# A change to a kernel

A Trainium2 kernel in raw Bass. Each change is traced through the code before it is run; then its result is given, and at the end why.

## The inputs

From the reference program:

~~~python
kernel_name = 'mk_conv_preact_d1_conv_nchw256_r2_d849b3'
_drawn_inputs = setup_inputs
def setup_inputs(seed: int=0):
    np.random.seed(seed)
    _w = jnp.asarray
    def _rec_inputs():
        import jax
        import jax.numpy as jnp
        _gk = jax.random.key(seed)
        x = -0.0002091 + 1 * jax.random.normal(jax.random.fold_in(_gk, 1), (32, 128, 56, 56), jnp.float32)
        return x
    x = _rec_inputs()
    def _L0_conv_setup():
        import jax, jax.numpy as jnp
        import numpy as np
        THRESHOLD = 0.05
        def _quantize(weight, Wp, Wn):
            max_val = jnp.max(jnp.abs(weight))
            safe_max = jnp.where(max_val > 0, max_val, jnp.ones_like(max_val))
            w_norm = jnp.where(max_val > 0, weight / safe_max, weight)
            delta = THRESHOLD * jnp.max(jnp.abs(w_norm))
            tern = jnp.where(w_norm > delta, 1.0, jnp.where(w_norm < -delta, -1.0, 0.0)).astype(weight.dtype)
            wq = jnp.where(tern > 0, Wp[0] * tern, jnp.where(tern < 0, Wn[0] * tern, tern))
            return wq
        key = jax.random.key(seed)
        k1, k2, k3 = jax.random.split(key, 3)
        x = jax.random.normal(k1, (32, 128, 56, 56), dtype=jnp.float32)
        weight = jax.random.normal(k2, (128, 128, 3, 3), dtype=jnp.float32) * 0.05
        bias = jax.random.normal(k3, (128,), dtype=jnp.float32) * 0.01
        Wp = jnp.ones((1,), dtype=jnp.float32)
        Wn = jnp.ones((1,), dtype=jnp.float32)
        return {'x': x, 'weight': weight, 'bias': bias, 'Wp': Wp, 'Wn': Wn}
    _L0_conv_all = _L0_conv_setup()
    _L0_conv_in = {k: v for k, v in _L0_conv_all.items() if k in ('weight', 'bias', 'Wp', 'Wn')}
    del _L0_conv_all
    return {'x': x, 'L0_conv_weight': _L0_conv_in['weight'], 'L0_conv_bias': _L0_conv_in['bias'], 'L0_conv_Wp': _L0_conv_in['Wp'], 'L0_conv_Wn': _L0_conv_in['Wn']}
def setup_inputs(seed=0):
    import zlib
    import numpy as np
    out = dict(_drawn_inputs(seed))
    spreads = {}
    factors = {'L0_conv_bias': 174.019}
    for name, (base, spread) in spreads.items():
        noise = np.random.default_rng([zlib.crc32(name.encode()), seed]).standard_normal(out[name].shape)
        drawn = base * np.exp(spread * noise) if base else spread * noise
        out[name] = jnp.asarray(drawn.astype(out[name].dtype))
    for name, factor in factors.items():
        out[name] = (out[name] * factor).astype(out[name].dtype)
    return out
~~~

## The kernel

This version passes the check below. Parts that the changes do not touch are left out, as marked.

~~~python
from contextlib import ExitStack
import concourse.bass as bass
from concourse import mybir
P = 128
GROUPS = 32
EPS = 1e-5
THRESHOLD = 0.05
NORM_SCALE = 256.0
X_BUFS = 4
HALVES = 2
C, D, A, B = range(4)
EVEN, ODD = range(2)
BANKS = 4
VAR_COL, MEAN_COL = 510, 511
HI, LO = range(2)
PSUM_BANK = 512
WARM_UP = 6
TURNS = (0.5, -0.5, -1.0)
ALU = mybir.AluOpType
ACT = mybir.ActivationFunctionType
F16 = mybir.dt.float16
F32 = mybir.dt.float32
I32 = mybir.dt.int32
AX_X = mybir.AxisListType.X
def conv_preact_kernel(nc, x, weight, bias, wp, wn, out):
    N_IMG, CH, H, W = x.shape
    TAPS = 3
    PAIRS = H // 2
    ROWS = PAIRS // HALVES
    COLS = ROWS * W
    BANK_ROWS = PAIRS // BANKS
    BANK_COLS = BANK_ROWS * W
    GROUP_N = CH // GROUPS * H * W
# ... lines 34 to 38 left out
    with ExitStack() as ctx:
        def sb(name, shape, dt=F32):
            return ctx.enter_context(nc.sbuf_tensor(name, shape, dt))
        def sem(name):
            return ctx.enter_context(nc.semaphore(name))
        x_sb = [sb(f"x{b}", [P, H, W]) for b in range(X_BUFS)]
        plane = [sb(f"plane{j}", [P, PAIRS, W]) for j in range(4)]
        parts = sb("parts", [P, 2, 4, 2, PAIRS, W], F16)
        c_sb = sb("c_sb", [P, BANKS, BANK_ROWS, W])
        d_sb = sb("d_sb", [P, BANKS, BANK_ROWS, W])
        y_sb = [sb(f"y{b}", [P, H, W]) for b in range(X_BUFS)]
        junk = sb("junk", [P, H * W], F16)
        w_raw = y_sb[1][:].rearrange("p h w -> p (h w)")[:, 0:P * TAPS * TAPS]
# ... lines 52 to 54 left out
        turn = sb("turn", [P, len(TURNS), P], F16)
        ident = sb("ident", [P, P])
        group_mean = sb("group_mean", [P, P])
        w_absmax = sb("w_absmax", [P, 1])
        w_max = sb("w_max", [P, 1])
        w_consts = sb("w_consts", [P, 8])
        bias_sb = sb("bias_sb", [P, 1])
        wp_sb = sb("wp_sb", [P, 1])
        wn_sb = sb("wn_sb", [P, 1])
        equal = sb("equal", [P, 1])
# ... lines 65 to 68 left out
        sums = sb("sums", [P, X_BUFS, 2])
        first_sum = sb("first_sum", [P, 1])
        negmean = sb("negmean", [P, X_BUFS])
        neg2mean = sb("neg2mean", [P, X_BUFS])
# ... lines 73 to 76 left out
        norm_scale = sb("norm_scale", [P, X_BUFS])
        even_ps = ctx.enter_context(nc.psum_tensor("even_rows", [P, BANKS * PSUM_BANK], F32))
        odd_ps = ctx.enter_context(nc.psum_tensor("odd_rows", [P, BANKS * PSUM_BANK], F32))
        STATS_BANK = (BANKS - 1) * PSUM_BANK
# ... lines 81 to 85 left out
        x_loaded = [sem(f"x_loaded{b}") for b in range(X_BUFS)]
# ... lines 87 to 96 left out
        half_x_loaded = sem("half_x_loaded")
        half_hi_ready = sem("half_hi_ready")
        half_lo_ready = sem("half_lo_ready")
        w_step = sem("w_step")
# ... lines 101 to 103 left out
        w_ternary = sem("w_ternary")
        w_turned = sem("w_turned")
        w_ready = sem("w_ready")
        sum_ready = sem("sum_ready")
        mean_summed = sem("mean_summed")
        negmean_ready = sem("negmean_ready")
        sumsq_ready = sem("sumsq_ready")
        var_summed = sem("var_summed")
        var_ready = sem("var_ready")
# ... lines 113 to 117 left out
        plane_ready = [sem(f"plane_ready{j}") for j in range(4)]
        hi_ready = [sem(f"hi_ready{j}") for j in range(4)]
        lo_ready = [sem(f"lo_ready{j}") for j in range(4)]
# ... lines 121 to 130 left out
        def wait(eng, s, value):
            if not (isinstance(value, int) and value <= 0):
                eng.wait_ge(s, value)
# ... lines 134 to 139 left out
            def count(self, per=1, plus=0):
                return self.q * (per * X_BUFS) + (self.j * per + plus)
            def half(self, h, per=1, plus=0):
                return self.count(HALVES * per, h * per + plus)
        def slots(p, eng, emit, ahead=3):
            q0 = p * N_IMG // X_BUFS
            def edge_slot(k):
                emit(*[Image(q0, k + d) if 0 <= k + d < N_IMG else None for d in range(-1, ahead)])
# ... lines 148 to 155 left out
        def turned_ps(j):
            ps, bank = {C: (even_ps, 0), D: (even_ps, 1), A: (odd_ps, 1), B: (odd_ps, 2)}[j]
            return ps[:, bank * PSUM_BANK:bank * PSUM_BANK + TAPS * P]
        def b_slice(img):
            return slice(img.buf, img.buf + 1)
        def part(img, j, which):
            return parts[:, img.pair, j, which]
        def half_rows(t, h):
            return t[:, h * ROWS:(h + 1) * ROWS, :]
        def rows_of(t, h, odd):
            return t[:].rearrange("p (b r o) w -> p b r o w", b=BANKS, o=2)[:, 2 * h:2 * h + 2, :, odd, :]
# ... lines 167 to 206 left out
                def emit(prev, now, nxt, far, third, fourth):
                    if nxt and not now:
                        for img in (nxt, far, third, fourth):
                            if img.buf != nxt.buf or img is nxt:
                                if p == 0 and img is far:
                                    sp.wait_ge(w_loaded, 16)
                                load(img, 0, first=img is nxt)
                                load(img, 1, first=img is nxt)
                    if now and fourth:
                        x_free(fourth)
                        load(fourth, 0)
                        load(fourth, 1)
                    if prev and now:
                        store(prev, 0)
                        store(prev, 1, by_vector=p == 0 and not nxt)
                    elif prev:
                        store_last(prev)
                    if p and now and nxt and not far:
                        load_last_output(nxt)
# ... lines 226 to 239 left out
        def _(pool):
# ... lines 241 to 254 left out
                nc.gpsimd.affine_select(out=turn[:, i], in_=turn[:, i], compare_op=ALU.not_equal, fill=by, base=0,
                                        pattern=[[-1, P]], channel_multiplier=1).then_inc(consts_ready, 1)
            def run(p):
                def difference_b(img):
                    pool.wait_ge(x_loaded[img.buf], img.turn * 32 + 32)
                    wait(pool, lo_ready[B], img.count())
                    pool.wait_ge(lo_ready[C], img.count(plus=1))
                    even = x_sb[img.buf][:, 0:H:2, :]
                    nc.gpsimd.tensor_tensor(plane[B][:, 0:PAIRS - 1, :], even[:, 0:PAIRS - 1, :], even[:, 1:, :],
                                            ALU.subtract).then_inc(plane_ready[B], 1)
                def add_residual(img, h):
                    written = img.half(h, 1, 1)
                    if not isinstance(written, int):
                        written = pool.to_reg(written)
                    pool.wait_ge(consts_ready, 2 + len(TURNS))
                    pool.wait_ge(even_done, written)
                    pool.wait_ge(odd_done, written)
                    y = y_sb[img.buf][:, 2 * ROWS * h:2 * ROWS * (h + 1), :].rearrange("p h w -> p (h w)")
                    of = (out_dram if p else x_dram)[img.count(plus=-p * N_IMG)][:, h * 2 * COLS:(h + 1) * 2 * COLS]
                    pool.dma_start(y, of, accum_op=ALU.add).then_inc(residual_added[img.buf][h], 16)
                def emit(prev, now, nxt, far):
                    if now and nxt:
                        difference_b(nxt)
                    if now and nxt:
                        add_residual(now, 0)
                        if far or p:
                            add_residual(now, 1)
                slots(p, pool, emit)
# ... lines 283 to 287 left out
        def _(act):
# ... lines 289 to 294 left out
            def run(p):
                def copy_c(img):
                    if p == 0:
                        act.wait_ge(scale_ready, 1)
                        act.wait_ge(bias_loaded, 16)
                    act.wait_ge(product_done[C], img.half(HALVES - 1, 1, 1))
                    wait(act, odd_done, img.half(0))
                    nc.scalar.activation(c_sb[:], product_ps(EVEN), ACT.Identity, bias=(no_bias if p else bias_sb)[:, 0:1],
                                         scale=out_scale[:, p, 0:1]).then_inc(c_ready, 1)
                def copy_d(img):
                    act.wait_ge(product_done[D], img.half(HALVES - 1, 1, 1))
                    wait(act, even_done, img.half(0))
                    nc.scalar.activation(d_sb[:], product_ps(ODD), ACT.Identity, bias=(no_bias if p else bias_sb)[:, 0:1],
                                         scale=out_scale[:, p, 1:2]).then_inc(d_ready, 1)
                def make_hi(img, j):
                    act.wait_ge(scale_of_x_ready, img.count(plus=1))
                    act.wait_ge(plane_ready[j], img.count(plus=1))
                    if j in (A, B):
                        act.wait_ge(edges_ready, img.count(plus=1))
                    wait(act, product_done[j], img.count(HALVES, -HALVES))
                    nc.scalar.activation(part(img, j, HI), plane[j][:], ACT.Copy,
                                         scale=norm_scale[:, b_slice(img)]).then_inc(hi_ready[j], 1)
                def sum_x(img):
                    act.wait_ge(x_loaded[img.buf], img.turn * 32 + 32)
                    wait(act, sumsq_ready, img.count())
                    nc.scalar.activation(junk[:], x_sb[img.buf][:].rearrange("p h w -> p (h w)"), ACT.Copy,
                                         accum_out=sums[:, img.buf, 1:2]).then_inc(sum_ready, 1)
                def sum_first_x(img):
                    act.wait_ge(half_x_loaded, 16 * (p + 1))
                    wait(act, sumsq_ready, img.count())
                    halves = [x_sb[img.buf][:, 2 * ROWS * h:2 * ROWS * (h + 1), :].rearrange("p h w -> p (h w)")
                              for h in range(HALVES)]
                    nc.scalar.activation(junk[:, 0:2 * COLS], halves[0], ACT.Copy,
                                         accum_out=first_sum[:]).then_inc(x_loaded[img.buf], 16)
                    act.wait_ge(x_loaded[img.buf], img.turn * 32 + 32)
                    nc.scalar.activation(junk[:, 2 * COLS:4 * COLS], halves[1], ACT.Copy,
                                         accum_out=sums[:, img.buf, 1:2]).then_inc(sum_ready, 1)
                def make_first_hi(img):
                    act.wait_ge(scale_of_x_ready, img.count(plus=1))
                    act.wait_ge(plane_ready[C], img.count(plus=1))
                    wait(act, product_done[C], img.count(HALVES, -HALVES))
                    for h, ready in ((0, half_hi_ready), (1, hi_ready[C])):
                        nc.scalar.activation(half_rows(part(img, C, HI), h), half_rows(plane[C], h), ACT.Copy,
                                             scale=norm_scale[:, b_slice(img)]).then_inc(ready, 1)
                def take_mean(img):
                    act.wait_ge(mean_summed, img.count(plus=1))
                    b = b_slice(img)
                    nc.scalar.activation(neg2mean[:, b], mean_ps, ACT.Copy, scale=2.0)
                    nc.scalar.activation(negmean[:, b], mean_ps, ACT.Copy).then_inc(negmean_ready, 1)
                def edges(img):
                    act.wait_ge(negmean_ready, img.count(plus=1))
                    for j in (A, B):
                        wait(act, lo_ready[j], img.count())
                    xs, bias = x_sb[img.buf], negmean[:, b_slice(img)]
                    nc.scalar.activation(plane[A][:, 0, :], xs[:, 1, :], ACT.Identity, bias=bias)
                    nc.scalar.activation(plane[B][:, PAIRS - 1, :], xs[:, H - 2, :], ACT.Identity,
                                         bias=bias).then_inc(edges_ready, 1)
                def sum_squares(img):
                    act.wait_ge(negmean_ready, img.count(plus=1))
                    act.wait_ge(sum_ready, img.count(plus=1))
                    nc.scalar.activation(junk[:], x_sb[img.buf][:].rearrange("p h w -> p (h w)"), ACT.Square,
                                         bias=negmean[:, b_slice(img)],
                                         accum_out=sums[:, img.buf, 0:1]).then_inc(sumsq_ready, 1)
                def root(img):
                    act.wait_ge(var_ready, img.count(plus=1))
                    nc.scalar.activation(std[:, b_slice(img)], neg_var[:, b_slice(img)], ACT.Sqrt,
                                         scale=-1.0).then_inc(std_ready, 1)
                def emit(prev, now, nxt, far):
                    first_slot, second_slot = not now and not prev, now and not prev
                    if first_slot:
                        sum_first_x(nxt)
                        take_mean(nxt)
                        sum_squares(nxt)
                        edges(nxt)
                        root(nxt)
                        sum_x(far)
                        make_first_hi(nxt)
                        make_hi(nxt, D)
                    if second_slot:
                        take_mean(nxt)
                        sum_squares(nxt)
                        make_hi(now, A)
                        copy_c(now)
                        make_hi(now, B)
                        root(nxt)
                        copy_d(now)
                        make_hi(nxt, C)
                        sum_x(far)
                    elif now:
                        third_slot = prev.j == 0 and prev.q == p * N_IMG // X_BUFS
                        if third_slot:
                            copy_c(now)
                        make_hi(now, A)
                        make_hi(now, B)
                        if nxt:
                            root(nxt)
                        if not third_slot:
                            copy_c(now)
                        if far:
                            sum_x(far)
                        copy_d(now)
                        if nxt:
                            make_hi(nxt, C)
                    if now:
                        if far:
                            take_mean(far)
                        if nxt:
                            make_hi(nxt, D)
                        if far:
                            sum_squares(far)
                        if nxt:
                            edges(nxt)
                slots(p, act, emit)
            run(0)
# ... lines 409 to 415 left out
        def _(dve):
            nc.vector.memset(no_bias[:], 0.0).then_inc(zero_ready, 1)
            steps = [0]
            def step(ins):
                steps[0] += 1
                ins.then_inc(w_step, 1)
                dve.wait_ge(w_step, steps[0])
            pos = w_pos[:].rearrange("p c h w -> p (c h w)")
            neg = w_neg[:].rearrange("p c h w -> p (c h w)")
            col = [w_consts[:, i:i + 1] for i in range(6)]
            def local_max():
                dve.wait_ge(w_loaded, 16)
                nc.vector.tensor_reduce(w_absmax[:], w_raw, AX_X, ALU.max,
                                        apply_absolute_value=True).then_inc(w_max_local, 1)
            def ternary_weights():
                dve.wait_ge(w_max_turned, 1)
                step(nc.vector.tensor_reduce(w_max[:], w_max_ps, AX_X, ALU.max))
                step(nc.vector.tensor_scalar(col[0], w_max[:], 0.0, None, ALU.is_equal))
                step(nc.vector.tensor_tensor(col[1], w_max[:], col[0], ALU.add))
                step(nc.vector.reciprocal(col[2], col[1]))
                nc.vector.tensor_scalar(w_raw, w_raw, col[2], None, ALU.mult)
                step(nc.vector.tensor_scalar(col[3], w_max[:], col[2], THRESHOLD, ALU.mult, ALU.mult))
                step(nc.vector.tensor_scalar(col[4], col[3], -1.0, None, ALU.mult))
                dve.wait_ge(scalars_loaded, 32)
                step(nc.vector.tensor_tensor(equal[:], wp_sb[:], wn_sb[:], ALU.is_equal))
                step(nc.vector.tensor_scalar(neg, w_raw, col[4], equal[:], ALU.is_lt, ALU.mult))
                nc.vector.scalar_tensor_tensor(pos, w_raw, col[3], neg, ALU.is_gt, ALU.subtract).then_inc(w_ternary, 1)
            def negative_weights():
                dve.wait_ge(w_loaded, 32)
                dve.wait_ge(w_ternary, 1)
                nc.vector.tensor_scalar(neg, w_raw, col[2], col[4], ALU.mult, ALU.is_lt).then_inc(w_ternary, 1)
            def output_scales():
                nc.vector.tensor_tensor(differ[:], wp_sb[0:1, :], wn_sb[0:1, :], ALU.not_equal).then_inc(flag_ready, 1)
                nc.vector.tensor_scalar(out_scale[:, 0, 0:1], wp_sb[:], 1.0 / NORM_SCALE, None, ALU.mult)
                nc.vector.tensor_scalar(out_scale[:, 0, 1:2], wp_sb[:], -1.0 / NORM_SCALE, None, ALU.mult)
                nc.vector.tensor_scalar(out_scale[:, 1, 0:1], wn_sb[:], -1.0 / NORM_SCALE, None, ALU.mult)
                nc.vector.tensor_scalar(out_scale[:, 1, 1:2], wn_sb[:], 1.0 / NORM_SCALE, None, ALU.mult).then_inc(scale_ready, 1)
            def run(p):
                def turned_weights(js):
                    for j in js:
                        wait(dve, product_done[j], p * N_IMG * HALVES)
                        dve.wait_ge(w_turned, 4 * p + j + 1)
                        nc.vector.tensor_copy(w_lhsT[:, j].rearrange("p k c -> p (k c)"), turned_ps(j)).then_inc(w_ready, 1)
                def plane_free(img, j):
                    dve.wait_ge(x_loaded[img.buf], img.turn * 32 + 32)
                    wait(dve, lo_ready[j], img.count())
                def make_c(img):
                    dve.wait_ge(negmean_ready, img.count(plus=1))
                    plane_free(img, C)
                    xs = x_sb[img.buf]
                    nc.vector.scalar_tensor_tensor(plane[C][:], xs[:, 0:H:2, :], neg2mean[:, b_slice(img)],
                                                   xs[:, 1:H:2, :], ALU.add, ALU.add).then_inc(plane_ready[C], 1)
                def make_d(img):
                    plane_free(img, D)
                    xs = x_sb[img.buf]
                    nc.vector.tensor_tensor(plane[D][:], xs[:, 1:H:2, :], xs[:, 0:H:2, :],
                                            ALU.subtract).then_inc(plane_ready[D], 1)
                def make_a(img):
                    plane_free(img, A)
                    odd = x_sb[img.buf][:, 1:H:2, :]
                    nc.vector.tensor_tensor(plane[A][:, 1:, :], odd[:, 1:, :], odd[:, 0:PAIRS - 1, :],
                                            ALU.subtract).then_inc(plane_ready[A], 1)
                def make_first_b(img):
                    plane_free(img, B)
                    even = x_sb[img.buf][:, 0:H:2, :]
                    nc.vector.tensor_tensor(plane[B][:, 0:PAIRS - 1, :], even[:, 0:PAIRS - 1, :], even[:, 1:, :],
                                            ALU.subtract).then_inc(plane_ready[B], 1)
                def variance(img):
                    dve.wait_ge(var_summed, img.count(plus=1))
                    by = (NORM_SCALE / 2) ** -2
                    nc.vector.tensor_scalar(neg_var[:, b_slice(img)], var_ps, by, -EPS * by,
                                            ALU.mult, ALU.add).then_inc(var_ready, 1)
                def first_rstd(img):
                    b = b_slice(img)
                    dve.wait_ge(std_ready, img.count(plus=1))
                    nc.vector.reciprocal(rstd0[:, b], std[:, b]).then_inc(rstd_ready, 1)
                def newton_factor(img):
                    b = b_slice(img)
                    dve.wait_ge(rstd_ready, img.count(plus=1))
                    nc.vector.tensor_scalar(newton[:, b], rstd0[:, b], rstd0[:, b], neg_var[:, b],
                                            ALU.mult, ALU.mult).then_inc(newton_ready, 1)
                def scale_of_x(img):
                    b = b_slice(img)
                    dve.wait_ge(newton_ready, img.count(plus=1))
                    nc.vector.tensor_scalar(norm_scale[:, b], newton[:, b], 3.0, rstd0[:, b],
                                            ALU.add, ALU.mult).then_inc(scale_of_x_ready, 1)
                def make_lo(img, j):
                    dve.wait_ge(hi_ready[j], img.count(plus=1))
                    nc.vector.scalar_tensor_tensor(part(img, j, LO), plane[j][:], norm_scale[:, b_slice(img)],
                                                   part(img, j, HI), ALU.mult, ALU.subtract).then_inc(lo_ready[j], 1)
                def make_first_lo(img):
                    for h, hi, lo in ((0, half_hi_ready, half_lo_ready), (1, hi_ready[C], lo_ready[C])):
                        dve.wait_ge(hi, p + 1 if h == 0 else img.count(plus=1))
                        nc.vector.scalar_tensor_tensor(half_rows(part(img, C, LO), h), half_rows(plane[C], h),
                                                       norm_scale[:, b_slice(img)], half_rows(part(img, C, HI), h),
                                                       ALU.mult, ALU.subtract).then_inc(lo, 1)
                def output_rows(img, h, odd):
                    prod, other, ready, done = ((A, d_sb, d_ready, even_done), (B, c_sb, c_ready, odd_done))[odd]
                    dve.wait_ge(product_done[prod], img.half(h, 1, 1))
                    dve.wait_ge(ready, img.count(plus=1))
                    wait(dve, y_stored[img.buf][h], img.turn * 16)
                    nc.vector.scalar_tensor_tensor(rows_of(y_sb[img.buf], h, odd), product_ps(odd, 2 * h, 2 * h + 2),
                                                   out_scale[:, p, 0:1], other[:, 2 * h:2 * h + 2],
                                                   ALU.mult, ALU.add).then_inc(done, 1)
# ... lines 520 to 543 left out
                def emit(prev, now, nxt, far):
                    first_slot, second_slot = not now and not prev, now and not prev
                    if first_slot:
                        if p == 0:
                            local_max()
                        make_d(nxt)
                        if p == 0:
                            ternary_weights()
                        variance(nxt)
                        make_c(nxt)
                        first_rstd(nxt)
                        newton_factor(nxt)
                        scale_of_x(nxt)
                        turned_weights((C, D))
                        make_first_lo(nxt)
                    if second_slot:
                        turned_weights((A, B))
                        make_lo(now, D)
                        make_a(now)
                        make_first_b(now)
                        variance(nxt)
                        if p == 0:
                            output_scales()
                        make_lo(now, A)
                        make_c(nxt)
                        first_rstd(nxt)
                        newton_factor(nxt)
                        scale_of_x(nxt)
                        make_lo(now, B)
                        make_d(nxt)
                        make_lo(nxt, C)
                    elif now:
                        third_slot = prev.j == 0 and prev.q == p * N_IMG // X_BUFS
                        make_lo(now, D)
                        if third_slot:
                            make_a(now)
                        if nxt:
                            variance(nxt)
                        make_lo(now, A)
                        if nxt:
                            first_rstd(nxt)
                            make_c(nxt)
                            newton_factor(nxt)
                            make_d(nxt)
                            scale_of_x(nxt)
# ... lines 589 to 612 left out
        def _(pe):
            def run(p):
                def turn_max():
                    pe.wait_ge(w_max_local, 1)
                    nc.tensor.transpose(w_max_ps, w_absmax[:].broadcast_to([P, P]), ident[:]).then_inc(w_max_turned, 1)
                def turn_weights():
                    pe.wait_ge(w_ternary, p + 1)
                    taps = {C: ((0, 0), (1, 0), (2, 0)), D: ((0, 1), (1, 0), (2, 1)), A: ((0, 2),), B: ((2, 2),)}
                    for j in range(4):
                        for kw in range(TAPS):
                            for n, (kh, t) in enumerate(taps[j]):
                                ins = nc.tensor.matmul(turned_ps(j)[:, kw * P:(kw + 1) * P],
                                                       (w_neg if p else w_pos)[:, :, kh, kw], turn[:, t],
                                                       start=n == 0, stop=n == len(taps[j]) - 1)
                        ins.then_inc(w_turned, 1)
                def warm_up():
                    for _ in range(WARM_UP):
                        nc.tensor.matmul(odd_ps[:, 0:TAPS * P], turn[:, 0],
                                         turn[:].rearrange("p k c -> p (k c)"), start=True, stop=True)
                def sum_first_mean(img):
                    pe.wait_ge(sum_ready, img.count(plus=1))
                    nc.tensor.matmul(mean_ps, group_mean[:], first_sum[:], start=True, stop=False)
                    nc.tensor.matmul(mean_ps, group_mean[:], sums[:, img.buf, 1:2], start=False,
                                     stop=True).then_inc(mean_summed, 1)
                def sum_mean(img, start):
                    pe.wait_ge(sum_ready, img.count(plus=1))
                    nc.tensor.matmul(mean_ps, group_mean[:], sums[:, img.buf, 1:2], start=start, stop=True,
                                     skip_group_check=not start).then_inc(mean_summed, 1)
                def sum_var(img, start):
                    pe.wait_ge(sumsq_ready, img.count(plus=1))
                    nc.tensor.matmul(var_ps, group_mean[:], sums[:, img.buf, 0:1], start=start, stop=True,
                                     skip_group_check=not start).then_inc(var_summed, 1)
                def multiply(img, prod, b, done=None):
                    odd = prod in (D, B)
                    for kw, which in ((1, HI), (0, HI), (0, LO), (2, HI), (2, LO), (1, LO)):
                        to, of = max(1 - kw, 0), max(kw - 1, 0)
                        n = W - abs(kw - 1)
                        ins = nc.tensor.matmul(product_ps(odd, b, b + 1)[:, 0, :, to:to + n], w_lhsT[:, prod, kw, :],
                                               part(img, prod, which)[:, b * BANK_ROWS:(b + 1) * BANK_ROWS, of:of + n],
                                               start=(kw, which) == (1, HI) and prod in (C, D), stop=(kw, which) == (1, LO),
                                               skip_group_check=prod in (A, B))
                    if b % 2:
                        ins.then_inc(product_done[prod], 1)
                    elif done:
                        ins.then_inc(done, 1)
                def emit(prev, now, nxt, far):
                    first_slot, second_slot = not now and not prev, now and not prev
                    if first_slot:
                        wait(pe, odd_done, nxt.half(0))
                        wait(pe, even_done, nxt.half(0))
                        if p == 0:
                            turn_max()
                        sum_first_mean(nxt)
                        pe.wait_ge(negmean_ready, nxt.count(plus=1))
                        sum_var(nxt, start=True)
                        turn_weights()
                        warm_up()
                        pe.wait_ge(var_ready, nxt.count(plus=1))
                        sum_mean(far, start=True)
                    if second_slot:
                        pe.wait_ge(w_ready, 4 * p + 2)
                    if now:
                        if second_slot:
                            pe.wait_ge(half_lo_ready, p + 1)
                        else:
                            pe.wait_ge(lo_ready[C], now.count(plus=1))
                        wait(pe, even_done, now.half(0, 1, -1))
                        multiply(now, C, 0)
                        multiply(now, C, 1)
                        if second_slot:
                            pe.wait_ge(lo_ready[C], now.count(plus=1))
                        wait(pe, even_done, now.half(0))
                        multiply(now, C, 2)
                        multiply(now, C, 3)
                        wait(pe, odd_done, now.half(0))
                        if nxt and not second_slot:
                            sum_var(nxt, start=True)
                        pe.wait_ge(lo_ready[D], now.count(plus=1))
                        if second_slot:
                            pe.wait_ge(w_ready, 4 * p + 4)
                        multiply(now, D, 0)
                        multiply(now, D, 1)
                        if second_slot:
                            pe.wait_ge(negmean_ready, nxt.count(plus=1))
                            sum_var(nxt, start=True)
                        multiply(now, D, 2)
                        if nxt:
                            pe.wait_ge(var_ready, nxt.count(plus=1))
                        multiply(now, D, 3)
                        pe.wait_ge(lo_ready[A], now.count(plus=1))
                        pe.wait_ge(c_ready, now.count(plus=1))
                        for b in range(BANKS):
                            multiply(now, A, b)
                        pe.wait_ge(lo_ready[B], now.count(plus=1))
                        pe.wait_ge(d_ready, now.count(plus=1))
                        if far and not second_slot:
                            sum_mean(far, start=False)
                        multiply(now, B, 0)
                        multiply(now, B, 1)
                        multiply(now, B, 2, done=None if nxt else last_bank_done)
                        if second_slot:
                            sum_mean(far, start=False)
                        if far:
                            pe.wait_ge(negmean_ready, far.count(plus=1))
                        multiply(now, B, 3)
                slots(p, pe, emit)
# ... lines 719 to 723 left out
_INS = ['x', 'L0_conv_weight', 'L0_conv_bias', 'L0_conv_Wp', 'L0_conv_Wn']
def kernel(**inputs):
# ... lines 726 to 731 left out
    for name in _INS:
        a = _np.ascontiguousarray(inputs[name])
        arrays[f"in_{name}_dram"] = a
        args.append(nc.dram_tensor(f"in_{name}_dram", a.shape, _mybir.dt.from_np(a.dtype), kind="ExternalInput").ap())
    shape = inputs['x'].shape
    args.append(nc.dram_tensor("out_0_dram", shape, _mybir.dt.float32, kind="ExternalOutput").ap())
# ... lines 738 to 741 left out
~~~

## The check

Each version is built for the chip and then run in the instruction-level simulator with its race detector on. The run must end, and the outputs must be finite and agree with the reference within bounds. A version can fail by a data race, a semaphore race, a deadlock, NaN or inf, wrong values, a read of memory that it has not written, or a refusal by the build. The simulator fills memory that was never written with NaN and refuses most reads of bytes that still belong to an earlier tile. The race detector takes semaphore waits and drains, with what follows from them, as order. Queue order serves between TensorE's matmuls and transposes, except in the row-tile case below; on another engine it does not order a compute instruction's write after an earlier compute instruction's read, whatever the distance. It also counts as data races, when nothing orders them, two engines on one PSUM bank and 32-partition quadrant, reads included; two matmuls from different row tiles of one tiling mode into one bank and quadrant; and two Pool instructions in which different Q7 cores both read or both write the same 16 partitions, the cores being counted from each operand's start partition. A wait on an engine's compute instruction covers its earlier compute instructions. Most reads of SBUF or PSUM bytes last written under another tensor's name are refused, padding included.

## Change 1, to the kernel above

~~~diff
--- before.py
+++ after.py
@@ -43,6 +43,7 @@
             return ctx.enter_context(nc.semaphore(name))
         x_sb = [sb(f"x{b}", [P, H, W]) for b in range(X_BUFS)]
         plane = [sb(f"plane{j}", [P, PAIRS, W]) for j in range(4)]
+        other_c = sb("other_c", [P, PAIRS, W])
         parts = sb("parts", [P, 2, 4, 2, PAIRS, W], F16)
         c_sb = sb("c_sb", [P, BANKS, BANK_ROWS, W])
         d_sb = sb("d_sb", [P, BANKS, BANK_ROWS, W])
@@ -57,7 +58,8 @@
         group_mean = sb("group_mean", [P, P])
         w_absmax = sb("w_absmax", [P, 1])
         w_max = sb("w_max", [P, 1])
-        w_consts = sb("w_consts", [P, 8])
+        above = sb("above", [P, 1])
+        below = sb("below", [P, 1])
         bias_sb = sb("bias_sb", [P, 1])
         wp_sb = sb("wp_sb", [P, 1])
         wn_sb = sb("wn_sb", [P, 1])
@@ -156,6 +158,8 @@
         def turned_ps(j):
             ps, bank = {C: (even_ps, 0), D: (even_ps, 1), A: (odd_ps, 1), B: (odd_ps, 2)}[j]
             return ps[:, bank * PSUM_BANK:bank * PSUM_BANK + TAPS * P]
+        def plane_of(img, j):
+            return other_c if j == C and img.pair else plane[j]
         def b_slice(img):
             return slice(img.buf, img.buf + 1)
         def part(img, j, which):
@@ -255,10 +259,13 @@
                 nc.gpsimd.affine_select(out=turn[:, i], in_=turn[:, i], compare_op=ALU.not_equal, fill=by, base=0,
                                         pattern=[[-1, P]], channel_multiplier=1).then_inc(consts_ready, 1)
             def run(p):
-                def difference_b(img):
+                def difference_b(img, first=False):
                     pool.wait_ge(x_loaded[img.buf], img.turn * 32 + 32)
                     wait(pool, lo_ready[B], img.count())
-                    pool.wait_ge(lo_ready[C], img.count(plus=1))
+                    if first:
+                        pool.wait_ge(w_ternary, p + 1)
+                    else:
+                        pool.wait_ge(lo_ready[C], img.count(plus=1))
                     even = x_sb[img.buf][:, 0:H:2, :]
                     nc.gpsimd.tensor_tensor(plane[B][:, 0:PAIRS - 1, :], even[:, 0:PAIRS - 1, :], even[:, 1:, :],
                                             ALU.subtract).then_inc(plane_ready[B], 1)
@@ -273,8 +280,8 @@
                     of = (out_dram if p else x_dram)[img.count(plus=-p * N_IMG)][:, h * 2 * COLS:(h + 1) * 2 * COLS]
                     pool.dma_start(y, of, accum_op=ALU.add).then_inc(residual_added[img.buf][h], 16)
                 def emit(prev, now, nxt, far):
-                    if now and nxt:
-                        difference_b(nxt)
+                    if nxt:
+                        difference_b(nxt, first=not now)
                     if now and nxt:
                         add_residual(now, 0)
                         if far or p:
@@ -312,29 +319,20 @@
                     if j in (A, B):
                         act.wait_ge(edges_ready, img.count(plus=1))
                     wait(act, product_done[j], img.count(HALVES, -HALVES))
-                    nc.scalar.activation(part(img, j, HI), plane[j][:], ACT.Copy,
+                    nc.scalar.activation(part(img, j, HI), plane_of(img, j)[:], ACT.Copy,
                                          scale=norm_scale[:, b_slice(img)]).then_inc(hi_ready[j], 1)
-                def sum_x(img):
-                    act.wait_ge(x_loaded[img.buf], img.turn * 32 + 32)
-                    wait(act, sumsq_ready, img.count())
-                    nc.scalar.activation(junk[:], x_sb[img.buf][:].rearrange("p h w -> p (h w)"), ACT.Copy,
-                                         accum_out=sums[:, img.buf, 1:2]).then_inc(sum_ready, 1)
-                def sum_first_x(img):
-                    act.wait_ge(half_x_loaded, 16 * (p + 1))
-                    wait(act, sumsq_ready, img.count())
-                    halves = [x_sb[img.buf][:, 2 * ROWS * h:2 * ROWS * (h + 1), :].rearrange("p h w -> p (h w)")
-                              for h in range(HALVES)]
-                    nc.scalar.activation(junk[:, 0:2 * COLS], halves[0], ACT.Copy,
-                                         accum_out=first_sum[:]).then_inc(x_loaded[img.buf], 16)
-                    act.wait_ge(x_loaded[img.buf], img.turn * 32 + 32)
-                    nc.scalar.activation(junk[:, 2 * COLS:4 * COLS], halves[1], ACT.Copy,
-                                         accum_out=sums[:, img.buf, 1:2]).then_inc(sum_ready, 1)
+                def centre(img):
+                    act.wait_ge(sum_ready, img.count(plus=1))
+                    act.wait_ge(negmean_ready, img.count(plus=1))
+                    c = plane_of(img, C)
+                    nc.scalar.activation(c[:], c[:], ACT.Identity,
+                                         bias=neg2mean[:, b_slice(img)]).then_inc(plane_ready[C], 1)
                 def make_first_hi(img):
                     act.wait_ge(scale_of_x_ready, img.count(plus=1))
                     act.wait_ge(plane_ready[C], img.count(plus=1))
                     wait(act, product_done[C], img.count(HALVES, -HALVES))
                     for h, ready in ((0, half_hi_ready), (1, hi_ready[C])):
-                        nc.scalar.activation(half_rows(part(img, C, HI), h), half_rows(plane[C], h), ACT.Copy,
+                        nc.scalar.activation(half_rows(part(img, C, HI), h), half_rows(plane_of(img, C), h), ACT.Copy,
                                              scale=norm_scale[:, b_slice(img)]).then_inc(ready, 1)
                 def take_mean(img):
                     act.wait_ge(mean_summed, img.count(plus=1))
@@ -351,7 +349,6 @@
                                          bias=bias).then_inc(edges_ready, 1)
                 def sum_squares(img):
                     act.wait_ge(negmean_ready, img.count(plus=1))
-                    act.wait_ge(sum_ready, img.count(plus=1))
                     nc.scalar.activation(junk[:], x_sb[img.buf][:].rearrange("p h w -> p (h w)"), ACT.Square,
                                          bias=negmean[:, b_slice(img)],
                                          accum_out=sums[:, img.buf, 0:1]).then_inc(sumsq_ready, 1)
@@ -362,36 +359,29 @@
                 def emit(prev, now, nxt, far):
                     first_slot, second_slot = not now and not prev, now and not prev
                     if first_slot:
-                        sum_first_x(nxt)
                         take_mean(nxt)
                         sum_squares(nxt)
+                        centre(nxt)
+                        root(nxt)
                         edges(nxt)
-                        root(nxt)
-                        sum_x(far)
                         make_first_hi(nxt)
                         make_hi(nxt, D)
                     if second_slot:
+                        make_hi(now, B)
                         take_mean(nxt)
                         sum_squares(nxt)
                         make_hi(now, A)
                         copy_c(now)
-                        make_hi(now, B)
                         root(nxt)
+                        centre(nxt)
                         copy_d(now)
                         make_hi(nxt, C)
-                        sum_x(far)
                     elif now:
-                        third_slot = prev.j == 0 and prev.q == p * N_IMG // X_BUFS
-                        if third_slot:
-                            copy_c(now)
                         make_hi(now, A)
                         make_hi(now, B)
                         if nxt:
                             root(nxt)
-                        if not third_slot:
-                            copy_c(now)
-                        if far:
-                            sum_x(far)
+                        copy_c(now)
                         copy_d(now)
                         if nxt:
                             make_hi(nxt, C)
@@ -402,6 +392,7 @@
                             make_hi(nxt, D)
                         if far:
                             sum_squares(far)
+                            centre(far)
                         if nxt:
                             edges(nxt)
                 slots(p, act, emit)
@@ -422,7 +413,6 @@
                 dve.wait_ge(w_step, steps[0])
             pos = w_pos[:].rearrange("p c h w -> p (c h w)")
             neg = w_neg[:].rearrange("p c h w -> p (c h w)")
-            col = [w_consts[:, i:i + 1] for i in range(6)]
             def local_max():
                 dve.wait_ge(w_loaded, 16)
                 nc.vector.tensor_reduce(w_absmax[:], w_raw, AX_X, ALU.max,
@@ -430,20 +420,17 @@
             def ternary_weights():
                 dve.wait_ge(w_max_turned, 1)
                 step(nc.vector.tensor_reduce(w_max[:], w_max_ps, AX_X, ALU.max))
-                step(nc.vector.tensor_scalar(col[0], w_max[:], 0.0, None, ALU.is_equal))
-                step(nc.vector.tensor_tensor(col[1], w_max[:], col[0], ALU.add))
-                step(nc.vector.reciprocal(col[2], col[1]))
-                nc.vector.tensor_scalar(w_raw, w_raw, col[2], None, ALU.mult)
-                step(nc.vector.tensor_scalar(col[3], w_max[:], col[2], THRESHOLD, ALU.mult, ALU.mult))
-                step(nc.vector.tensor_scalar(col[4], col[3], -1.0, None, ALU.mult))
+                nc.vector.tensor_scalar(above[:], w_max[:], THRESHOLD, None, ALU.mult)
+                nc.vector.tensor_scalar(below[:], w_max[:], -THRESHOLD, None, ALU.mult).then_inc(w_step, 1)
+                steps[0] += 1
                 dve.wait_ge(scalars_loaded, 32)
                 step(nc.vector.tensor_tensor(equal[:], wp_sb[:], wn_sb[:], ALU.is_equal))
-                step(nc.vector.tensor_scalar(neg, w_raw, col[4], equal[:], ALU.is_lt, ALU.mult))
-                nc.vector.scalar_tensor_tensor(pos, w_raw, col[3], neg, ALU.is_gt, ALU.subtract).then_inc(w_ternary, 1)
+                step(nc.vector.tensor_scalar(neg, w_raw, below[:], equal[:], ALU.is_lt, ALU.mult))
+                nc.vector.scalar_tensor_tensor(pos, w_raw, above[:], neg, ALU.is_gt, ALU.subtract).then_inc(w_ternary, 1)
             def negative_weights():
                 dve.wait_ge(w_loaded, 32)
                 dve.wait_ge(w_ternary, 1)
-                nc.vector.tensor_scalar(neg, w_raw, col[2], col[4], ALU.mult, ALU.is_lt).then_inc(w_ternary, 1)
+                nc.vector.tensor_scalar(neg, w_raw, below[:], None, ALU.is_lt).then_inc(w_ternary, 1)
             def output_scales():
                 nc.vector.tensor_tensor(differ[:], wp_sb[0:1, :], wn_sb[0:1, :], ALU.not_equal).then_inc(flag_ready, 1)
                 nc.vector.tensor_scalar(out_scale[:, 0, 0:1], wp_sb[:], 1.0 / NORM_SCALE, None, ALU.mult)
@@ -460,11 +447,25 @@
                     dve.wait_ge(x_loaded[img.buf], img.turn * 32 + 32)
                     wait(dve, lo_ready[j], img.count())
                 def make_c(img):
-                    dve.wait_ge(negmean_ready, img.count(plus=1))
-                    plane_free(img, C)
+                    dve.wait_ge(x_loaded[img.buf], img.turn * 32 + 32)
+                    wait(dve, lo_ready[C], img.count(plus=-1))
                     xs = x_sb[img.buf]
-                    nc.vector.scalar_tensor_tensor(plane[C][:], xs[:, 0:H:2, :], neg2mean[:, b_slice(img)],
-                                                   xs[:, 1:H:2, :], ALU.add, ALU.add).then_inc(plane_ready[C], 1)
+                    nc.vector.scalar_tensor_tensor(plane_of(img, C)[:], xs[:, 0:H:2, :], 1.0, xs[:, 1:H:2, :], ALU.mult, ALU.add,
+                                                   accum_out=sums[:, img.buf, 1:2]).then_inc(sum_ready, 1)
+                def make_first_c(img, h):
+                    if h == 0:
+                        dve.wait_ge(half_x_loaded, 16 * (p + 1))
+                        wait(dve, lo_ready[C], img.count(plus=-1))
+                    else:
+                        dve.wait_ge(x_loaded[img.buf], img.turn * 32 + 32)
+                    xs, rows = x_sb[img.buf], slice(h * ROWS, (h + 1) * ROWS)
+                    ins = nc.vector.scalar_tensor_tensor(plane_of(img, C)[:, rows], xs[:, 0:H:2, :][:, rows], 1.0, xs[:, 1:H:2, :][:, rows],
+                                                         ALU.mult, ALU.add,
+                                                         accum_out=sums[:, img.buf, 1:2] if h else first_sum[:])
+                    if h == 0:
+                        ins.then_inc(x_loaded[img.buf], 16)
+                    else:
+                        ins.then_inc(sum_ready, 1)
                 def make_d(img):
                     plane_free(img, D)
                     xs = x_sb[img.buf]
@@ -475,11 +476,6 @@
                     odd = x_sb[img.buf][:, 1:H:2, :]
                     nc.vector.tensor_tensor(plane[A][:, 1:, :], odd[:, 1:, :], odd[:, 0:PAIRS - 1, :],
                                             ALU.subtract).then_inc(plane_ready[A], 1)
-                def make_first_b(img):
-                    plane_free(img, B)
-                    even = x_sb[img.buf][:, 0:H:2, :]
-                    nc.vector.tensor_tensor(plane[B][:, 0:PAIRS - 1, :], even[:, 0:PAIRS - 1, :], even[:, 1:, :],
-                                            ALU.subtract).then_inc(plane_ready[B], 1)
                 def variance(img):
                     dve.wait_ge(var_summed, img.count(plus=1))
                     by = (NORM_SCALE / 2) ** -2
@@ -501,12 +497,12 @@
                                             ALU.add, ALU.mult).then_inc(scale_of_x_ready, 1)
                 def make_lo(img, j):
                     dve.wait_ge(hi_ready[j], img.count(plus=1))
-                    nc.vector.scalar_tensor_tensor(part(img, j, LO), plane[j][:], norm_scale[:, b_slice(img)],
+                    nc.vector.scalar_tensor_tensor(part(img, j, LO), plane_of(img, j)[:], norm_scale[:, b_slice(img)],
                                                    part(img, j, HI), ALU.mult, ALU.subtract).then_inc(lo_ready[j], 1)
                 def make_first_lo(img):
                     for h, hi, lo in ((0, half_hi_ready, half_lo_ready), (1, hi_ready[C], lo_ready[C])):
                         dve.wait_ge(hi, p + 1 if h == 0 else img.count(plus=1))
-                        nc.vector.scalar_tensor_tensor(half_rows(part(img, C, LO), h), half_rows(plane[C], h),
+                        nc.vector.scalar_tensor_tensor(half_rows(part(img, C, LO), h), half_rows(plane_of(img, C), h),
                                                        norm_scale[:, b_slice(img)], half_rows(part(img, C, HI), h),
                                                        ALU.mult, ALU.subtract).then_inc(lo, 1)
                 def output_rows(img, h, odd):
@@ -544,45 +540,46 @@
                 def emit(prev, now, nxt, far):
                     first_slot, second_slot = not now and not prev, now and not prev
                     if first_slot:
+                        make_first_c(nxt, 0)
                         if p == 0:
                             local_max()
+                        make_first_c(nxt, 1)
                         make_d(nxt)
                         if p == 0:
                             ternary_weights()
                         variance(nxt)
-                        make_c(nxt)
+                        turned_weights((C, D))
                         first_rstd(nxt)
                         newton_factor(nxt)
                         scale_of_x(nxt)
-                        turned_weights((C, D))
                         make_first_lo(nxt)
+                        make_c(far)
                     if second_slot:
-                        turned_weights((A, B))
                         make_lo(now, D)
                         make_a(now)
-                        make_first_b(now)
-                        variance(nxt)
+                        turned_weights((A, B))
                         if p == 0:
                             output_scales()
+                        make_lo(now, B)
                         make_lo(now, A)
-                        make_c(nxt)
+                        make_d(nxt)
+                        variance(nxt)
+                        make_a(nxt)
                         first_rstd(nxt)
                         newton_factor(nxt)
                         scale_of_x(nxt)
-                        make_lo(now, B)
-                        make_d(nxt)
+                        make_c(far)
                         make_lo(nxt, C)
                     elif now:
-                        third_slot = prev.j == 0 and prev.q == p * N_IMG // X_BUFS
                         make_lo(now, D)
-                        if third_slot:
-                            make_a(now)
                         if nxt:
                             variance(nxt)
                         make_lo(now, A)
                         if nxt:
                             first_rstd(nxt)
-                            make_c(nxt)
+                        if far:
+                            make_c(far)
+                        if nxt:
                             newton_factor(nxt)
                             make_d(nxt)
                             scale_of_x(nxt)
@@ -664,11 +661,10 @@
                             turn_max()
                         sum_first_mean(nxt)
                         pe.wait_ge(negmean_ready, nxt.count(plus=1))
+                        turn_weights()
                         sum_var(nxt, start=True)
-                        turn_weights()
                         warm_up()
                         pe.wait_ge(var_ready, nxt.count(plus=1))
-                        sum_mean(far, start=True)
                     if second_slot:
                         pe.wait_ge(w_ready, 4 * p + 2)
                     if now:
@@ -689,14 +685,14 @@
                             sum_var(nxt, start=True)
                         pe.wait_ge(lo_ready[D], now.count(plus=1))
                         if second_slot:
-                            pe.wait_ge(w_ready, 4 * p + 4)
+                            sum_mean(nxt, start=True)
                         multiply(now, D, 0)
                         multiply(now, D, 1)
+                        multiply(now, D, 2)
                         if second_slot:
                             pe.wait_ge(negmean_ready, nxt.count(plus=1))
-                            sum_var(nxt, start=True)
-                        multiply(now, D, 2)
-                        if nxt:
+                            pe.wait_ge(w_ready, 4 * p + 4)
+                        elif nxt:
                             pe.wait_ge(var_ready, nxt.count(plus=1))
                         multiply(now, D, 3)
                         pe.wait_ge(lo_ready[A], now.count(plus=1))
@@ -711,6 +707,8 @@
                         multiply(now, B, 1)
                         multiply(now, B, 2, done=None if nxt else last_bank_done)
                         if second_slot:
+                            sum_var(nxt, start=False)
+                            pe.wait_ge(var_ready, nxt.count(plus=1))
                             sum_mean(far, start=False)
                         if far:
                             pe.wait_ge(negmean_ready, far.count(plus=1))
~~~

### Trace

1. The diff, in its order:
- Adds `other_c`, [P, 28, 56] fp32. `w_consts` gives way to `above` and `below`. `plane_of` picks `other_c` for plane C when `img.pair` is set.
- Pool: `difference_b` also runs in the first slot, waiting `w_ternary` instead of `lo_ready[C]`.
- ACT: `make_hi` and `make_first_hi` read `plane_of`. `sum_x` and `sum_first_x` go. `centre` adds `neg2mean` in place and increments `plane_ready[C]`. `sum_squares` loses its `sum_ready` wait. The slot orders change.
- DVE: weights are compared unnormalised. `make_c` and `make_first_c` write plane C and `sums[..., 1:2]` through `accum_out` and increment `sum_ready`. `make_first_b` goes. The slot orders change.
- PE, first slot: `turn_weights` precedes `sum_var`, and `sum_mean(far)` goes.
- PE, second slot: `sum_mean(nxt, start=True)` before D bank 0; `sum_var(nxt, start=False)` moves after `multiply(now, B, 2)`.

2. Space. Bytes per partition: x 50176, planes 25088, parts 50176, c_sb and d_sb 12544, y 50176, junk 6272, sum 194432. `other_c` adds 6272, giving 200704. `turn` 768, `ident` 512 and `group_mean` 512 give 202496. The declarations of `w_pos`, `w_neg` and `w_lhsT` are left out. As F16, matching the F16 `turn` operand, they take 2304 + 2304 + 3072 = 7680, giving 210176. The small [P, few] tensors add under 1 KiB if padded to 32 bytes. The Trainium skill's SBUF page leaves about 208 KiB, 212992 bytes. It fits under that dtype reading, which the left-out lines would settle.

3. Weights. `above` and `below` read `w_max`, whose `step` waited. `below` increments `w_step` to 2 and `steps[0] += 1` makes 2. The `equal` step then waits for 3, which covers both. `neg` is waited for before `pos`. With `w_max` positive, w > 0.05·max is the same test up to rounding. With `w_max` zero both bounds are 0 and nothing is selected. This closes.

4. Plane C reuse. Image n waits `lo_ready[C] >= n-1`, so images up to n-2 have finished LO, and each LO waited for its HI. Plane C alternates by `img.pair`, so the last user was n-2. For n = 0 and 1 the value is not positive and the wait is skipped. Closed by `wait(dve, lo_ready[C], img.count(plus=-1))`.

5. Does `junk` lose an order now that `sum_x` is gone? `sum_squares(1)` waits `negmean_ready >= 2`, fed by `take_mean(1)` after `mean_summed >= 2`. PE issues that `sum_mean` after `sum_var(0)`, which waited `sumsq_ready >= 1`. The chain closes it.

6. First slot, p = 0.
- DVE: `make_first_c(nxt, 0)` waits `half_x_loaded >= 16`, then adds 16 to `x_loaded[0]`. Part 1 waits 32, then sets `sum_ready` = 1.
- PE: `sum_first_mean` gives `mean_summed` = 1.
- ACT: `take_mean` gives `negmean_ready` = 1, `sum_squares` gives `sumsq_ready` = 1, and `centre` finds `sum_ready` = 1.
- DVE: `ternary_weights` sets `w_ternary` = 1.
- PE: `turn_weights`, then `sum_var` gives `var_summed` = 1. DVE `variance` gives `var_ready` = 1, and ACT `root` passes.
- Pool: `difference_b(first)` sees `w_ternary` = 1.
- DVE: after `make_first_lo`, `make_c(far)` sets `sum_ready` = 2.
The slot completes.

7. Does the first-slot `difference_b` race with `edges`? Pool writes rows 0 to 26 of plane B, `edges` writes row 27, and `make_hi(B)` waits on both `plane_ready[B]` and `edges_ready`. Closed.

8. PSUM bits in the second slot. `product_ps` and the definitions of the stats columns are left out. From `VAR_COL` 510, `MEAN_COL` 511 and `STATS_BANK`, the statistics appear to share bank 3 with a 392-column product. `sum_mean(nxt, start=True)` is read by ACT before D bank 3, because of the `negmean_ready` wait. D bank 3 starts with `start=True` and clears the bank's bits, as the Trainium skill's PSUM page states. The later `sum_var(nxt, start=False)` at column 510 and `sum_mean(far, start=False)` at column 511 each find a clear bit and overwrite. The values would be right.

9. Second slot: can each engine advance? now = image 0, nxt = image 1.
- ACT order: `make_hi(now, B)`, `take_mean(nxt)`, `sum_squares(nxt)`, `make_hi(now, A)`, `copy_c(now)`, `root(nxt)`, `centre(nxt)`, `copy_d(now)`.
- PE: C banks 0 to 3, then `sum_mean(nxt)` with `sum_ready` = 2 met, then D banks 0 to 2. It waits `negmean_ready >= 2`, given by ACT's `take_mean(1)`, and `w_ready >= 4`, then runs D bank 3.
- A waits `lo_ready[A] >= 1` and `c_ready >= 1`. ACT's `copy_c(0)` needs only product C, so A runs.
- Next comes `pe.wait_ge(lo_ready[B], ...)`, met, since DVE issues `make_lo(now, B)` before `variance(nxt)`.
- Then `pe.wait_ge(d_ready, now.count(plus=1))`, that is `d_ready >= 1`.

10. Who supplies `d_ready` = 1? Only `copy_d(now)` on ACT, queued behind `root(nxt)`. `root(nxt)` begins `act.wait_ge(var_ready, img.count(plus=1))`, that is 2. `var_ready` = 2 comes from DVE's `variance(nxt)`, which waits `var_summed >= 2`. `var_summed` = 2 comes from PE's `sum_var(nxt, start=False)`, issued after `multiply(now, B, 2)` and so after the `d_ready` wait.

11. Could another `sum_var(nxt)` break the ring? The earlier one in this slot is under `if nxt and not second_slot`, which is false here. The one between D banks 1 and 2 was removed. The first slot's call served image 0 and left `var_summed` at 1. A wait at the head of an engine's stream holds everything behind it. The ring stands: PE on `d_ready`, ACT on `var_ready`, DVE on `var_summed`.

12. Later slots. There `sum_var(nxt, start=True)` comes before the D products, so `root(nxt)` could pass before `copy_d(now)`. The cycle belongs to the second slot alone, but that slot is always reached. Pool cannot free it, since it increments none of the three semaphores.

13. Weighing. Memory reuse, the accumulators and the weight thresholds close on the printed lines, the PSUM bits only on step 8's reading of the left-out definitions, and no race was found before the second slot. The ring of step 10 holds on every schedule: image 0's `copy_d` sits behind image 1's `root`, while image 1's variance matmul sits behind image 0's `d_ready`. The forecast is a deadlock in the second slot of the first pass.

Verdict before the run: it deadlocks (chance of passing: 2 in 100).

### Result

The version failed with a data race.

~~~text
PsumBankConflict: PSUM bank conflict (core 0): PE WRITE(odd_rows) and the earlier DVE READ(odd_rows) both use PSUM bank 5, partitions 0-31, and nothing orders them: the earlier instruction is DVE instruction #23 and engine PE is only synchronized with DVE instructions through #21.
Prior Instruction I-2110 : DVE TensorCopy wait:S[w_turned]>=3 out=[dt.float16@w_lhsT_set+768:[[1536, 128], [1, 384]]] in=[dt.float32@odd_rows_set+512:[[2048, 128], [1, 384]]]  update:S[w_ready]++1
Current Instruction I-3296 :  PE Matmult out=[dt.float32@odd_rows_set+512:[[2048, 128], [1, 392]]] in=[dt.float16@parts_set+3528:[[25088, 128], [1, 392]], dt.float16@w_lhsT_set+512:[[1536, 128], [1, 128]]] start_tensor_calc=True stop_tensor_calc=False tile_size=(128, 128) tile_position=(0, 0) 
~~~

## Trying a fix

The message sets PE's write of `odd_rows` at 512, 392 columns, against DVE instruction #23, the `tensor_copy` of `turned_ps(A)` out of `odd_rows+512`; PE is synchronized only through DVE #21. The write is the first matmul of `multiply(now, D, 1)`. `turned_ps(B)` is bank 2, so D bank 2 has the same fault. The change moved `pe.wait_ge(w_ready, 4 * p + 4)` from before D bank 0 to after D bank 2. One repair puts that wait before D bank 1; D bank 0 touches neither turned bank, so the wait can follow it. Steps 9 to 11 found a second fault that this one hid: `copy_d(now)` queued behind `root(nxt)`. Issuing `copy_d(now)` first breaks the ring and keeps the statistics matmuls where the change put them.

~~~diff
--- before.py
+++ after.py
@@ -373,7 +373,7 @@
                         make_hi(now, A)
                         copy_c(now)
+                        copy_d(now)
                         root(nxt)
                         centre(nxt)
-                        copy_d(now)
                         make_hi(nxt, C)
                     elif now:
@@ -688,9 +688,10 @@
                             sum_mean(nxt, start=True)
                         multiply(now, D, 0)
+                        if second_slot:
+                            pe.wait_ge(w_ready, 4 * p + 4)
                         multiply(now, D, 1)
                         multiply(now, D, 2)
                         if second_slot:
                             pe.wait_ge(negmean_ready, nxt.count(plus=1))
-                            pe.wait_ge(w_ready, 4 * p + 4)
                         elif nxt:
                             pe.wait_ge(var_ready, nxt.count(plus=1))
~~~

`w_ready` at 4 covers both DVE copies before D banks 1 and 2, and DVE reaches them without needing product D. `copy_d(0)` needs only product D, so `d_ready` lets PE reach `sum_var(1)`, then `variance(1)` and `root(1)` follow. D bank 3 left the bit of the variance column clear, so `start=False` overwrites. The risk lies in the left-out `x_free` and the tail of the DVE slots, and in faults later than the first stop. The printed waits close, so a pass is likelier than not. Chance of passing: 77 in 100.

The patched version passed the check.

The run confirms that the patched version is clean in the simulator; it was not run on a chip. The patch cures the fault. D banks 1 and 2 again follow the two copies, and image 1's `root` now follows `copy_d(0)`. The try's claim that D bank 3 clears the variance column's bit rests on the left-out definitions of the statistics columns, as step 8 says. Issuing `turned_weights((A, B))` before `make_lo(now, D)` is another place to mend the race. The `copy_d` hunk was not tested alone.

## Why change 1 failed

The check counts two engines on one PSUM bank and quadrant as a race unless a wait orders them. Before the change two orders protected these lines: PE's `w_ready` wait stood ahead of D bank 0, and DVE issued `turned_weights((A, B))` before `make_lo(now, D)`, so PE's `lo_ready[D]` wait covered the copies as well. Change 1 removed both.

The Trainium skill's PSUM page calls such an overlap a hardware error with wrong reads, and D's products could also overwrite weights not yet copied. A chip is at risk whenever the two overlap.

The second fault has its own rule: an engine's wait holds everything queued behind it, so a ring of such waits ends on no schedule. Before the change `sum_var(nxt, start=True)` stood ahead of D bank 2, before the `d_ready` wait.

The trace in hindsight. Step 9 missed the race. It ran "D banks 0 to 2", then noted that PE waits "`w_ready >= 4`, then runs D bank 3", treating that wait only as something to be met, never asking what it protected. Step 1 listed neither its move nor the move of `turned_weights((A, B))`, and no step visited `turned_ps` for A and B. The printed map `A: (odd_ps, 1), B: (odd_ps, 2)` beside `odd = prod in (D, B)` was enough to find the shared banks. Step 13's "no race was found before the second slot" left the second slot's D banks 1 and 2 unexamined for a bank shared with another engine. Step 9's "`copy_c(0)` needs only product C" is false as well: in the first pass `copy_c` also waits `scale_ready` and `bias_loaded`. DVE issues `output_scales` before `make_lo(now, B)` and `variance(nxt)`, so this does not change the ring.

The ring of steps 10 and 11 stands in the failing code (not run), but PE meets D bank 1 before the `d_ready` wait, so the forecast of a deadlock as the result was wrong. The patched version lacks the ring, since `copy_d(now)` precedes `root(nxt)`.

To carry over. When a change moves a PE wait past matmuls, or moves the other engine's reads behind the instruction whose semaphore covered them, map each matmul between the old and new place to its PSUM bank and quadrants, and find any other engine's read or write there that no remaining wait orders.
